# A change to a kernel

A Trainium2 kernel in raw Bass. Each change is traced through the code before it is run; then its result is given, and at the end why.

## The reference

~~~python
import numpy as np
import jax
import jax.numpy as jnp
def _softmax(x, axis=-1):
    return jax.nn.softmax(x, axis=axis)
def _gelu(x):
    return jax.nn.gelu(x, approximate=True)
def _silu(x):
    return jax.nn.silu(x)
def _sigmoid(x):
    return jax.nn.sigmoid(x)
def _layernorm(x, axis=-1, eps=1e-05):
    m = jnp.mean(x, axis=axis, keepdims=True)
    v = jnp.var(x, axis=axis, keepdims=True)
    return (x - m) / jnp.sqrt(v + eps)
def _scatter_add(tgt, idx, src, axis=0):
    return tgt.at[idx].add(src)
def _segment_sum(src, seg, n):
    return jax.ops.segment_sum(src, seg, n)
kernel_name = 'mk_adj_preln_d1_adj_r2_28c775'
def setup_inputs(seed: int=0):
    np.random.seed(seed)
    _w = jnp.asarray
    def _rec_inputs():
        import jax
        import jax.numpy as jnp
        _gk = jax.random.key(seed)
        x = -0.000929 + 1 * jax.random.normal(jax.random.fold_in(_gk, 1), (8192, 128), jnp.float32)
        _a = jax.random.bernoulli(jax.random.fold_in(_gk, 2), 0.000976562, (8192, 8192))
        _af = _a.astype(jnp.float32)
        adj = _af
        return (x, adj)
    x, adj = _rec_inputs()
    def _L0_gnn_setup():
        import jax, jax.numpy as jnp
        import numpy as np
        N, D = (4096, 128)
        EDGE_PROB = 0.005
        COS_EPS = 1e-08
        key = jax.random.key(seed)
        kx, ka = jax.random.split(key)
        x = jax.random.normal(kx, (N, D), dtype=jnp.float32)
        adj = (jax.random.uniform(ka, (N, N)) < EDGE_PROB).astype(jnp.float32)
        return {'t': jnp.float32(0.0), 'x': x, 'adj': adj, 'alpha': jnp.float32(0.5), 'beta': jnp.float32(1.0)}
    _L0_gnn_all = _L0_gnn_setup()
    _L0_gnn_in = {k: v for k, v in _L0_gnn_all.items() if k in ('t', 'alpha', 'beta')}
    del _L0_gnn_all
    return {'x': x, 'adj': adj, 'L0_gnn_t': _L0_gnn_in['t'], 'L0_gnn_alpha': _L0_gnn_in['alpha'], 'L0_gnn_beta': _L0_gnn_in['beta']}
def reference(x, adj, L0_gnn_t, L0_gnn_alpha, L0_gnn_beta):
    import jax
    import jax.numpy as jnp
    def _L0_gnn_ref(t, x, adj, alpha, beta):
        import jax, jax.numpy as jnp
        import numpy as np
        N, D = (4096, 128)
        EDGE_PROB = 0.005
        COS_EPS = 1e-08
        deg = jnp.clip(adj.sum(axis=1), 1.0)
        dis = deg ** (-0.5)
        adj_norm = dis[:, None] * adj * dis[None, :]
        diffusion = adj_norm @ x - x
        norms = jnp.maximum(jnp.linalg.norm(x, axis=-1), COS_EPS)
        sim = x @ x.T / (norms[:, None] * norms[None, :])
        attn = jax.nn.softmax(beta * sim * adj, axis=1)
        attn = jax.lax.stop_gradient(attn)
        return diffusion + jax.nn.sigmoid(alpha) * (attn @ x - x)
    h = jnp.maximum(_layernorm(x, axis=-1), 0.0)
    x = x + _L0_gnn_ref(L0_gnn_t, h, adj, L0_gnn_alpha, L0_gnn_beta)
    return x
_drawn_inputs = setup_inputs
def setup_inputs(seed=0):
    import zlib
    import numpy as np
    out = dict(_drawn_inputs(seed))
    spreads = {}
    factors = {}
    for name, (base, spread) in spreads.items():
        noise = np.random.default_rng([zlib.crc32(name.encode()), seed]).standard_normal(out[name].shape)
        drawn = base * np.exp(spread * noise) if base else spread * noise
        out[name] = jnp.asarray(drawn.astype(out[name].dtype))
    for name, factor in factors.items():
        out[name] = (out[name] * factor).astype(out[name].dtype)
    return out
~~~

## The kernel

This version passes the check below. Parts that the changes do not touch are left out, as marked.

~~~python
import numpy as np
import concourse.bass as bass
from concourse import mybir
P = 128
LN_EPS = 1e-5
COS_EPS = 1e-8
LN_SCALE = 14 * 0.6931471805599453
def gnn_block_kernel(nc, x, adj, alpha, beta, out):
    fp32 = mybir.dt.float32
    fp16 = mybir.dt.float16
    bf16 = mybir.dt.bfloat16
    fp8 = mybir.dt.float8e4
# ... lines 13 to 15 left out
    AX = mybir.AxisListType
    N = x.shape[0]
    TILES = N // P
    CH, Q, W, C, B = 4, 4, 4, 32, 4
    PT = 8
    PW = PT * P
    HALF = 512
    PANELS = TILES // PT
    UNITS = PANELS * TILES
    CHUNKS = PANELS * CH
    BLOCKS = CHUNKS * W
    GW = 16 * P
    HS = P + 2
# ... lines 29 to 45 stand in the diff
    x_again_v = x.rearrange("(p t r) d -> p r t d", t=PT, r=P)
    out_v = out.rearrange("(p t r) d -> p r t d", t=PT, r=P)
    adj_v = adj.rearrange("(p a c) j -> p c a j", a=32, c=C)
    at_dram = nc.dram_tensor("at_scratch", [CHUNKS, P, 4096], u32).ap()
    h_dram = nc.dram_tensor("h_scratch", [N, P], fp32).ap()
    h_v = h_dram.rearrange("(ch q w c b) d -> ch q c w (b d)", ch=CH, q=Q, w=W, c=C, b=B)
# ... lines 52 to 54 left out
    with ctx:
        def sb(name, shape, dt):
            return ctx.enter_context(nc.sbuf_tensor(name, shape, dt))
        def ps(name, shape, dt):
            return ctx.enter_context(nc.psum_tensor(name, shape, dt))
        def sem(name):
            return ctx.enter_context(nc.semaphore(name))
        arena = sb("arena", [P, 4 * 4096], fp32)
        uT_hi = sb("uT_hi", [P, N], fp16)
# ... lines 64 to 67 left out
        asb = sb("asb", [P, TILES, HS], fp32)
        ustage = sb("ustage", [P, 4096], fp32)
        ptmp = sb("ptmp", [P, GW], fp32)
        ident32 = sb("ident32", [P, P], fp32)
        ones32 = sb("ones32", [1, P], fp32)
        same_c = sb("same_c", [P, P], fp32)
        ab_row = sb("ab_row", [1, 2], fp32)
        ab = sb("ab", [P, 2], fp32)
        ebias = sb("ebias", [P, 2], fp32)
        gate = sb("gate", [P, 1], fp32)
        gate_tmp = sb("gate_tmp", [P, 2], fp32)
        neg_1_gate = sb("neg_1_gate", [P, 1], fp32)
        degs = sb("degs", [P, 2 * TILES], fp32)
        dis2 = sb("dis2", [P, 2 * TILES], fp32)
        small = sb("small", [P, 2 * TILES], fp32)
        gz = sb("gz", [P, TILES], fp32)
        mv = sb("mv", [P, TILES, 2], fp32)
# ... lines 85 to 91 stand in the diff
        ssq = sb("ssq", [P, TILES], fp32)
        rnorm = sb("rnorm", [P, TILES], fp32)
        cos_ps = ps("cos_ps", [P, 2, PW], fp32)
        top_ps = ps("top_ps", [P, 4, HALF], fp32)
        ab_ps = top_ps[:, 3, 0:2]
        pairs_ps = top_ps[:, 3, 0:256]
        upper_ps = top_ps[:, 3, 256:512]
# ... lines 99 to 104 stand in the diff
                 for s in range(RS)]
        rows_words = [arena[:, 4096 * (3 - s):4096 * (4 - s)].bitcast(u32).rearrange("p (a l) -> p a l", l=P)
                      for s in range(RS)]
        rows_pairs = [arena[:, 4096 * (3 - s):4096 * (4 - s)].bitcast(mybir.dt.uint16).rearrange("p (r l) -> p r l", l=P)
                      for s in range(RS)]
# ... lines 110 to 120 stand in the diff
        ehi = ustage[:, 0:2048].bitcast(fp16).rearrange("p (s i) -> p s i", s=ES)
        elo = ustage[:, 2048:4096].bitcast(fp16).rearrange("p (s i) -> p s i", s=ES)
        y = [uT_hi[:, :].rearrange("p (s k) -> p s k", k=2 * P), uT_lo[:, :].rearrange("p (s k) -> p s k", k=2 * P)]
        y32 = ptmp[:, :].rearrange("p (g i) -> p g i", g=4)
# ... lines 125 to 127 left out
        slot8 = [s.bitcast(fp8).rearrange("p (w i b) -> p w i b", w=W, b=B) for s in slots]
        slotw = [s.bitcast(u32) for s in slots]
        SL = len(slots)
        hp = ustage[:, 0:2 * PW].rearrange("p (k t d) -> p k t d", k=2, d=P)
        o2 = ptmp[:, :].rearrange("p (k t d) -> p k t d", k=2, d=P)
# ... lines 133 to 140 left out
        x_loaded = [sem(f"x_loaded{g}") for g in range(CH)]
        vec_chain = sem("vec_chain")
        var_ready = sem("var_ready")
        std_ready = sem("std_ready")
        ln_ready = sem("ln_ready")
        relu_done = sem("relu_done")
        hvar_ready = sem("hvar_ready")
        norm_root = sem("norm_root")
        rnorm_ready = sem("rnorm_ready")
        acc_added = sem("acc_added")
        place_ready = sem("place_ready")
        deg_moved = sem("deg_moved")
        deg_in_place = sem("deg_in_place")
# ... lines 154 to 159 stand in the diff
        h_kept = [sem(f"h_kept{g}") for g in range(CH)]
        rows_loaded = [sem(f"rows_loaded{s}") for s in range(RS)]
        rows_summed = sem("rows_summed")
        upper_ready = sem("upper_ready")
# ... lines 164 to 174 left out
        acc_copied = sem("acc_copied")
# ... lines 176 to 189 left out
        def _(sp):
# ... lines 191 to 195 left out
            def keep_h(g):
                sp.wait_ge(relu_done, 16 * (g + 1))
                for q in range(Q):
                    sp.dma_start(h_v[g, q], x_st[C * q:C * (q + 1), 16 * g:16 * (g + 1), :].rearrange("c (w b) d -> c w (b d)", b=B)
                                 ).then_inc(h_kept[g], 16)
# ... lines 201 to 204 left out
            for g in range(2, CH):
                for q in range(Q):
                    load_x(g, q)
            keep_h(0)
            keep_h(1)
            def h_stored(half):
                sp.wait_ge(h_kept[2 * half], 16 * Q)
                sp.wait_ge(h_kept[2 * half + 1], 16 * Q)
            for m in range(BLOCKS):
# ... lines 214 to 221 stand in the diff
                    h_stored(half)
                    for g in range(2):
                        for q in range(Q):
                            sp.dma_start(h_again[half][C * q:C * (q + 1), 16 * g:16 * (g + 1), :].rearrange("c (w b) d -> c w (b d)", b=B),
                                         h_v[2 * half + g, q]).then_inc(h_back[half], 16)
            sp.wait_ge(rows_summed, 8 * CHUNKS)
            for w in range(W):
                sp.wait_ge(at_stored[w], 16 * CHUNKS)
            for k in range(CHUNKS):
                if k == 1:
                    sp.wait_ge(x_done, UNITS)
                elif k == 2:
                    sp.wait_ge(elo_done, UNITS)
                elif k >= 3 and k < SL:
                    sp.wait_ge(y_scaled, 8 * (k - 2))
                if k >= SL:
                    before = k - SL
                    if before % CH == CH - 1:
                        sp.wait_ge(tiles_done, PT // 2 * (before // CH + 1))
                    else:
                        sp.wait_ge(at_used, (CH - 1) * (before // CH) + before % CH + 1)
                sp.dma_start(slotw[k % SL], at_dram[ORDER.index((k // CH, k % CH))]).then_inc(at_loaded[k % SL], 16)
        @block.gpsimd
        def _(pool):
# ... lines 246 to 252 left out
            def load_rows(k, part):
                panel, ch = ORDER[k]
                q, half = part // 2, part % 2
                of = slice(16 * half, 16 * (half + 1))
                pool.dma_start(rows8[k % RS][C * q:C * (q + 1), of, :],
                               adj_v[panel][:, of, 2048 * ch + 512 * q:2048 * ch + 512 * (q + 1)]).then_inc(rows_loaded[k % RS], 16)
            pool.wait_ge(x_loaded[0], 16 * Q)
            for k in range(RS):
                for part in range(8):
                    load_rows(k, part)
            def tail_of_h(four):
                tiles = slice(4 * four, 4 * (four + 1))
                pool.wait_ge(hhi_ready, four // 2 + 1)
                nc.gpsimd.tensor_tensor(hlo[:, tiles, :], x_st[:, tiles, :], h1[:, tiles, 0:P], ALU.subtract).then_inc(hlo_ready, 1)
            for four in range(4):
                tail_of_h(four)
            def rest(n):
                pool.wait_ge(ef_done, n + 1)
                if n >= ES:
# ... lines 272 to 279 stand in the diff
                    tail_of_h(tails[n])
                for k in range(RS, CHUNKS):
                    part = n - first_unit(k)
                    if 0 <= part < 8:
                        if part == 0:
                            pool.wait_ge(rows_summed, 8 * (k - RS + 1))
                            pool.wait_ge(at_ready, W * (k - RS + 1))
                        load_rows(k, part)
        @block.scalar
        def _(act):
            for g in range(2):
                for q in range(2, Q):
                    act.dma_start(x_st[C * q:C * (q + 1), 16 * g:16 * (g + 1), :].rearrange("c (w b) d -> c w (b d)", b=B),
                                  x_v[g, q]).then_inc(x_loaded[g], 16)
            act.wait_ge(ab_copied, 1)
            nc.scalar.activation(gate_tmp[:, 0:1], ab[:, 0:1], ACT.Exp, scale=-1.0).then_inc(alpha_exp, 1)
# ... lines 296 to 307 stand in the diff
            def ssq_root(g):
                of = slice(16 * g, 16 * (g + 1))
                act.wait_ge(hvar_ready, g + 1)
                rough_root(vb[:, of], ssq[:, of]).then_inc(norm_root, 1)
            def head_of_h(hb):
                act.wait_ge(relu_done, 8 * (hb + 1))
                nc.scalar.activation(h1[:, 8 * hb:8 * (hb + 1), 0:P], x_st[:, 8 * hb:8 * (hb + 1), :], ACT.Copy).then_inc(hhi_ready, 1)
            def second_unit_rows():
                act.wait_ge(rnorm_ready, 1)
                for s in range(8, 16):
                    last = nc.scalar.activation(unit[1][:, s - 8, :], x_st[:, s, :], ACT.Copy, scale=rnorm[:, s:s + 1])
                last.then_inc(u1_ready, 1)
            var_root(0)
            relu(0, 0, 16)
            var_root(1)
            ssq_root(0)
            second_unit_rows()
            head_of_h(0)
            head_of_h(1)
            relu(1, 0, 16)
# ... lines 328 to 335 stand in the diff
                    act.wait_ge(u_ready, 2 * groups - 1)
                t0 = panel * PT
                for k, n in ((0, 3), (1, 3), (2, 2)):
# ... lines 339 to 349 stand in the diff
                nc.scalar.activation(ehi[:, n % ES, :], xm[:, n % XS, :], ACT.Exp, bias=ebias[:, 0:1],
                                     scale=ab[:, 1:2]).then_inc(ehi_done, 1)
                if n >= XS:
# ... lines 353 to 368 stand in the diff
            def load_base(panel):
                act.dma_start(hp[:, panel % 2, :, :], h_again_v[panel]).then_inc(base_loaded[panel % 2], 16)
                act.dma_start(o2[:, panel % 2, :, :], x_again_v[panel]).then_inc(base_loaded[panel % 2], 16)
            act.wait_ge(dis_ready, 1)
            for g in range(FOURS):
# ... lines 374 to 377 left out
                for t in range(4):
                    s = g * 4 + t
                    last = nc.scalar.activation(y32[:, g % 4, t * P:(t + 1) * P], h_again[s // 32][:, s % 32, :], ACT.Copy,
# ... lines 381 to 386 left out
            for panel in range(PANELS):
                for half in range(2):
                    act.wait_ge(out_ready, 2 * panel + half + 1)
                    of = slice(4 * half, 4 * (half + 1))
                    act.dma_start(out_v[panel][:, of, :], o2[:, panel % 2, of, :]).then_inc(out_stored[panel % 2], 16)
                if panel + 2 < PANELS:
                    act.wait_ge(out_stored[panel % 2], 16 * 2 * (panel // 2 + 1))
                    load_base(panel + 2)
            for s in range(2):
                act.wait_ge(out_stored[s], 16 * 2 * (PANELS // 2))
        @block.vector
        def _(dve):
            chain = [0]
            def link(ins):
                chain[0] += 1
                ins.then_inc(vec_chain, 1)
                dve.wait_ge(vec_chain, chain[0])
            def refine_root(value, root, tmp, to):
                for step in range(3):
                    link(nc.vector.scalar_tensor_tensor(out=tmp, in0=value, scalar=-0.5, in1=root, op0=ALU.mult, op1=ALU.mult))
                    link(nc.vector.tensor_tensor(tmp, tmp, root, ALU.mult))
                    last = nc.vector.scalar_tensor_tensor(out=root if step < 2 else to, in0=tmp, scalar=1.5, in1=root,
# ... lines 409 to 416 left out
            nc.vector.tensor_copy(same_c[:, 3 * C:4 * C], same_c[:, 0:C]).then_inc(same_ready, 1)
# ... lines 418 to 420 left out
            nc.vector.tensor_scalar(ebias[:, 0:1], ebias[:, 1:2], LN_SCALE, None, ALU.add).then_inc(ab_copied, 1)
# ... lines 422 to 424 left out
            nc.vector.tensor_scalar(neg_1_gate[:, :], gate[:, :], -1.0, -1.0, ALU.mult, ALU.add).then_inc(scalars_ready, 1)
            def stats_of_x(g, first, last):
                dve.wait_ge(x_loaded[g], 16 * Q)
                for s in range(first, last):
                    ins = nc.vector.bn_stats(out=stats[:, s, :], in_=x_st[:, 16 * g + s, :])
                link(ins)
            def mean_var(g):
                for s in range(16):
                    ins = nc.vector.bn_aggr(out=mv[:, 16 * g + s, :], in_=stats[:, s, :])
                return ins
            def early_var(g):
                of = slice(16 * g, 16 * (g + 1))
                link(mean_var(g))
                nc.vector.tensor_scalar(va[:, of], mv[:, of, 1], LN_EPS, None, ALU.add).then_inc(var_ready, 1)
            def early_shift(g):
                of = slice(16 * g, 16 * (g + 1))
                dve.wait_ge(std_ready, g + 1)
                link(refine_root(va[:, of], vb[:, of], vc[:, of], rstd[:, of]))
                nc.vector.scalar_tensor_tensor(out=shift[:, of], in0=mv[:, of, 0], scalar=-1.0, in1=rstd[:, of],
                                               op0=ALU.mult, op1=ALU.mult).then_inc(ln_ready, 1)
            def stats_of_h(g, first, last):
                dve.wait_ge(relu_done, 16 * g + last)
# ... lines 447 to 462 stand in the diff
                refine_root(ssq[:, of], vb[:, of], vc[:, of], rnorm[:, of]).then_inc(rnorm_ready, 1)
            def late_step(value, root, tmp, to, step):
                near = late_ps[:, 0:value.shape[-1]]
                if step == 0:
                    link(nc.vector.tensor_copy(near, root))
                link(nc.vector.scalar_tensor_tensor(out=tmp, in0=value, scalar=-0.5, in1=near, op0=ALU.mult, op1=ALU.mult))
# ... lines 469 to 493 stand in the diff
                    dve.wait_ge(norm_root, g + 1)
                late_step(ssq[:, of], vb[:, of], vc[:, of], rnorm[:, of], step)
            def first_unit_rows():
                dve.wait_ge(rnorm_ready, 1)
                nc.vector.tensor_tensor(unit[0], x_st[:, 0:8, :], rnorm[:, 0:8].unsqueeze(2).to_broadcast([P, 8, P]),
                                        ALU.mult).then_inc(u_ready, 1)
            def late_unit_rows(hb):
# ... lines 501 to 514 stand in the diff
            early_shift(0)
            stats_of_x(1, 0, 16)
# ... lines 517 to 523 stand in the diff
            copy_uT(0, 0)
            copy_uT(1, 1)
            def turn(m):
                k, w = m // W, m % W
                if w == 0:
                    dve.wait_ge(rows_loaded[k % RS], 16 * 8 * (k // RS + 1))
                if m >= W:
                    dve.wait_ge(x_done, B * (m - W + 1))
                    dve.wait_ge(at_stored[w], 16 * k)
                nc.vector.transpose(at_words[:, w, :].rearrange("p (a r) -> p a r", r=32),
                                    rows_words[k % RS][:, :, 32 * w:32 * (w + 1)]).then_inc(at_ready, 1)
            def sum_rows(k, part):
                if part == 0:
                    dve.wait_ge(rows_loaded[k % RS], 16 * 8 * (k // RS + 1))
                of = slice(64 * (k % 4) + 8 * part, 64 * (k % 4) + 8 * (part + 1))
                nc.vector.tensor_reduce(out=pairs_ps[:, of], in_=rows_pairs[k % RS][:, 8 * part:8 * (part + 1), :],
                                        axis=AX.X, op=ALU.add).then_inc(rows_summed, 1)
            def sum_bytes(batch):
                dve.wait_ge(rows_summed, 8 * 4 * (batch + 1))
                link(nc.vector.tensor_scalar(upper_ps, pairs_ps, 1.0 / PAIR, MAGIC - 1.0 / 1024, ALU.mult, ALU.add))
                link(nc.vector.tensor_scalar(upper, upper_ps, MAGIC, 255.0 * EIGHT, ALU.subtract, ALU.mult))
# ... lines 545 to 553 stand in the diff
                    last = nc.vector.tensor_reduce(out=rowsums[:, col:col + 32], in_=part, axis=AX.XY, op=ALU.add)
                last.then_inc(rowsums_ready, 1)
            def make_place():
                spread = ident32[:, :].rearrange("k (c b) -> k b c", b=B)
                for q in range(Q):
                    nc.vector.tensor_copy(place[:, :, q, :], spread).then_inc(place_ready, 1)
            def add_acc(run):
                panel, _, behind = RUNS[run]
                dve.wait_ge(attn_done, 16 * behind)
                dve.wait_ge(acc_copied, panel + 1)
                t0 = panel * PT
                for k, n in ((0, 3), (1, 3), (2, 2)):
                    of = slice(t0 + 3 * k, t0 + 3 * k + n)
                    last = nc.vector.tensor_tensor(asb[:, of, 0:P + 1], top_ps[:, k, 0:n * HS].rearrange("p (t d) -> p t d", d=HS)[:, :, 0:P + 1],
                                                   asb[:, of, 0:P + 1], ALU.add)
                last.then_inc(acc_added, 1)
            def clip_deg():
                dve.wait_ge(deg_done, 1)
                for k in range(4):
                    on = slice(C * k, C * (k + 1))
                    nc.vector.tensor_scalar(degs[on, TILES:2 * TILES], deg_ps[on, :, k],
                                            1.0 / EIGHT, 1.0, ALU.mult, ALU.max).then_inc(deg_ready, 1)
            def move_deg():
                dve.wait_ge(deg_moved, 1)
                for q in range(Q):
                    on = slice(C * q, C * (q + 1))
                    nc.vector.tensor_copy(degs[on, 0:TILES].rearrange("p (ch w b) -> p b ch w", ch=CH, w=W), deg_at[on, q]).then_inc(deg_in_place, 1)
            def masked(n):
                m = n // B
                dve.wait_ge(at_ready, m + 1)
                dve.wait_ge(cos_done, n + 1)
                if n >= XS:
# ... lines 586 to 634 stand in the diff
                    clip_deg()
                if n == UNITS - 3:
                    move_deg()
            dve.wait_ge(deg_root, 1)
            refine_root(degs[:, :], dis2[:, :], small[:, :], dis2[:, :]).then_inc(dis_ready, 1)
            for g in range(FOURS):
# ... lines 641 to 643 left out
                link(nc.vector.tensor_copy(yg[:, :, 0:P], y32g))
                nc.vector.tensor_tensor(yg[:, :, P:2 * P], y32g, yg[:, :, 0:P], ALU.subtract).then_inc(y_ready, 1)
            dve.wait_ge(acc_copied, PANELS)
            link(nc.vector.reciprocal(vc[:, :], asb[:, :, P]))
            link(nc.vector.tensor_scalar(gz[:, :], vc[:, :], gate[:, 0:1], None, ALU.mult))
            for panel in range(PANELS):
                o = o2[:, panel % 2, :, :]
                dve.wait_ge(base_loaded[panel % 2], 16 * 2 * (panel // 2 + 1))
                link(nc.vector.scalar_tensor_tensor(out=o, in0=hp[:, panel % 2, :, :], scalar=neg_1_gate[:, 0:1], in1=o,
                                                    op0=ALU.mult, op1=ALU.add))
                for t in range(PT):
                    u = panel * PT + t
                    last = nc.vector.scalar_tensor_tensor(out=o[:, t, :], in0=asb[:, u, 0:P], scalar=gz[:, u:u + 1],
                                                          in1=o[:, t, :], op0=ALU.mult, op1=ALU.add)
                link(last)
                for bank in range(PT // 2):
                    two = (2 * bank, 2 * bank + 1)
                    dve.wait_ge(tiles_done, PT // 2 * panel + bank + 1)
                    for part in range(2):
                        for t in two:
                            last = nc.vector.scalar_tensor_tensor(out=o[:, t, :], in0=acc2[panel % 2][:, t, part * P:(part + 1) * P],
# ... lines 665 to 672 left out
        def _(pe):
# ... lines 674 to 677 left out
            def transposed(hb, slot):
                if hb == 1:
                    pe.wait_ge(u1_ready, 1)
                else:
                    pe.wait_ge(u_ready, max(hb, 1))
# ... lines 683 to 685 left out
                last.then_inc(uT_done, 1)
            def own(uT, s):
                return uT[:, :].rearrange("d (x y b) -> d x b y", y=P, b=B)[:, s // B, s % B]
            def columns(uT, panel, half):
                ch, q = panel // 2, 2 * (panel % 2) + half
                return uT[:, :].rearrange("d (ch w q z) -> d ch q w z", ch=CH, w=W, q=Q)[:, ch, q]
            def cosines(n):
                panel, ch = ORDER[n // 16]
                s = 16 * ch + n % 16
                if n in AHEAD:
                    pe.wait_ge(x_done, n)
                elif n - 1 in AHEAD:
# ... lines 698 to 704 stand in the diff
                        last = nc.tensor.matmul(cos_ps[:, slot_of(n), q * HALF:(q + 1) * HALF].rearrange("p (w z) -> p w z", w=W),
                                                own(mine, s), columns(src, panel, q),
                                                start=(m == 0), stop=(m == 2), skip_group_check=True)
                last.then_inc(cos_done, 1)
            def degrees():
# ... lines 710 to 716 stand in the diff
                pe.wait_ge(deg_ready, 4)
                for b in range(B):
                    last = nc.tensor.matmul(top_ps[:, 3, 256 + TILES * b:256 + TILES * (b + 1)],
                                            place[:, b].rearrange("k q c -> k (q c)"), degs[:, TILES:2 * TILES],
                                            start=(b == 0), stop=True, skip_group_check=True)
                last.then_inc(deg_moved, 1)
            def sums(n):
                run = RUN_OF[n // 16]
# ... lines 725 to 742 stand in the diff
                    head = ehi[:, n % ES, t * P:(t + 1) * P]
                    tail = elo[:, n % ES, t * P:(t + 1) * P]
                    nc.tensor.matmul(top_ps[:, bank, col:col + P + 1], head, h1[:, s, 0:P + 1],
                                     start=(first and t % 3 == 0), stop=final, skip_group_check=True)
                    nc.tensor.matmul(top_ps[:, bank, col:col + P], head, hlo[:, s, :],
                                     start=False, stop=final, skip_group_check=True)
                    last = nc.tensor.matmul(top_ps[:, bank, col:col + P + 1], tail, h1[:, s, 0:P + 1],
                                            start=False, stop=final, skip_group_check=True)
                last.then_inc(attn_done, 1)
            pe.wait_ge(relu_done, 16)
            for k in range(WARM):
# ... lines 754 to 764 left out
            for k in range(CHUNKS):
                panel, ch = k // CH, k % CH
                if k == 0:
                    pe.wait_ge(x_done, UNITS)
                if panel == 1 and ch == 0:
                    pe.wait_ge(acc_copied, PANELS)
                if panel >= 2 and ch == 0:
                    pe.wait_ge(out_ready, 2 * (panel - 1))
# ... lines 773 to 778 left out
                if ch < CH - 1:
                    for j in range(16):
                        if panel == 0 and j % 4 == 0:
                            pe.wait_ge(y_ready, 4 * ch + j // 4 + 1)
# ... lines 783 to 809 left out
~~~

## The check

Each version is built for the chip and then run in the instruction-level simulator with its race detector on. The run must end, and the outputs must be finite and agree with the reference within bounds. A version can fail by a data race, a semaphore race, a deadlock, NaN or inf, wrong values, a read of memory that it has not written, or a refusal by the build. The simulator fills memory that was never written with NaN and refuses most reads of bytes that still belong to an earlier tile.

## Change 1, to the kernel above

~~~diff
--- before.py
+++ after.py
@@ -29,17 +29,20 @@
     XS, ES = 2, 4
     HB = TILES // 8
     READY = 2
-    WARM = 40
+    WARM = 24
     LAG = 3
     RS = 3
     EIGHT = 56
     PAIR = 256 * EIGHT
     FOURS = TILES // 4
     MAGIC = 1.5 * 2.0 ** 23
-    AHEAD = {18: 2, 22: 3, 56: 4, 60: 5, 73: 6, 77: 7}
-    ORDER = [(0, 0), (1, 0), (1, 1), (0, 1), (0, 2), (0, 3), (1, 2), (1, 3)] + [(p, ch) for p in range(2, PANELS) for ch in range(CH)]
-    RUNS = [(0, 0, 1), (1, 1, 3), (0, 3, 6), (1, 6, 8)] + [(p, CH * p, CH * (p + 1)) for p in range(2, PANELS)]
+    AHEAD = {22: 2, 30: 3, 66: 4, 78: 5, 98: 6, 106: 7}
+    ORDER = [(0, 0), (1, 0), (1, 1), (2, 1), (2, 0), (0, 1), (0, 2), (0, 3), (1, 2), (1, 3), (2, 2), (2, 3)]
+    ORDER += [(p, ch) for p in range(3, PANELS) for ch in range(CH)]
+    RUNS = [(0, 0, 1), (1, 1, 3), (2, 3, 5), (0, 5, 8), (1, 8, 10), (2, 10, 12)] + [(p, CH * p, CH * (p + 1)) for p in range(3, PANELS)]
+    ADDED = (3, 4, 5)
     RUN_OF = {k: r for r, (p, k0, k1) in enumerate(RUNS) for k in range(k0, k1)}
+    SUM_UNITS = [n for n in range(8, UNITS) if n % B in (0, 3) and n != 72 or n % B == 2 and 142 <= n < 182][:8 * CHUNKS]
     def slot_of(n):
         return (n + sum(1 for m in AHEAD if m <= n)) % 2
     x_v = x.rearrange("(ch q w c b) d -> ch q c w (b d)", ch=CH, q=Q, w=W, c=C, b=B)
@@ -85,7 +88,6 @@
         va = sb("va", [P, TILES], fp32)
         vb = sb("vb", [P, TILES], fp32)
         vc = sb("vc", [P, TILES], fp32)
-        hv = sb("hv", [P, TILES, 2], fp32)
         bits_bias = sb("bits_bias", [P, 1], fp32)
         rstd = sb("rstd", [P, TILES], fp32)
         shift = sb("shift", [P, TILES], fp32)
@@ -99,6 +101,7 @@
         deg_ps = top_ps[:, 3, 0:256].rearrange("p (t k) -> p t k", k=4)
         deg_at = top_ps[:, 3, 256:512].rearrange("p (b ch q w) -> p q b ch w", b=B, ch=CH, q=Q)
         late_ps = top_ps[:, 3, 256:512]
+        hstats = late_ps[:, 64:160].rearrange("p (s k) -> p s k", k=6)
         at_words = arena[:, 0:4096].bitcast(u32).rearrange("p (w i) -> p w i", w=W)
         at8 = arena[:, 0:4096].bitcast(fp8).rearrange("p (w i b) -> p w i b", w=W, b=B)
         rows8 = [arena[:, 4096 * (3 - s):4096 * (4 - s)].bitcast(fp8).rearrange("p (a l) -> p a l", l=HALF)
@@ -110,11 +113,11 @@
         x_st = asb[:, :, :].rearrange("p s d -> p (s d)")[:, P:P + N].rearrange("p (s d) -> p s d", d=P)
         unit = [xe[:, PW * hb:PW * (hb + 1)] for hb in range(READY)] + [ptmp[:, PW:2 * PW]] * (HB - READY)
         unit = [u.rearrange("p (s d) -> p s d", d=P) for u in unit]
-        rowsums = ptmp[:, 0:320]
-        upper = ptmp[:, 320:576]
-        bytesums = ptmp[:, 576:832]
-        stats = ptmp[:, 832:928].rearrange("p (s k) -> p s k", k=6)
-        hstats = ptmp[:, 928:1024].rearrange("p (s k) -> p s k", k=6)
+        rowsums = ptmp[:, 0:384]
+        upper = ptmp[:, 384:640]
+        bytesums = ptmp[:, 640:896]
+        stats = ptmp[:, 896:992].rearrange("p (s k) -> p s k", k=6)
+        hmeans = ptmp[:, 992:1024].rearrange("p (s k) -> p s k", k=2)
         place = ptmp[:, 1024:1536].rearrange("k (b q c) -> k b q c", b=B, q=Q)
         xm = xe[:, 0:2 * PW].rearrange("p (s i) -> p s i", s=XS)
         ef = xe[:, 2 * PW:4 * PW].rearrange("p (s i) -> p s i", s=XS)
@@ -154,6 +157,7 @@
         u_ready = sem("u_ready")
         u1_ready = sem("u1_ready")
         uT_done = sem("uT_done")
+        uT_hi_copied = sem("uT_hi_copied")
         uT_copied = sem("uT_copied")
         hhi_ready = sem("hhi_ready")
         hlo_ready = sem("hlo_ready")
@@ -214,8 +218,8 @@
                 w = m % W
                 sp.wait_ge(at_ready, m + 1)
                 sp.dma_start(at_dram[m // W, :, 1024 * w:1024 * (w + 1)], at_words[:, w, :]).then_inc(at_stored[w], 16)
-                if m in (13, 16):
-                    keep_h(2 if m == 13 else 3)
+                if m in (14, 21):
+                    keep_h(2 if m == 14 else 3)
                 if m // W in (CHUNKS - 3, CHUNKS - 2) and w == W - 1:
                     half = m // W - (CHUNKS - 3)
                     sp.wait_ge(rows_summed, 8 * (m // W + 1))
@@ -272,8 +276,8 @@
                     pool.wait_ge(attn_done, n - ES + 1)
                 nc.gpsimd.tensor_tensor(elo[:, n % ES, :], ef[:, n % XS, :], ehi[:, n % ES, :], ALU.subtract).then_inc(elo_done, 1)
             def first_unit(k):
-                return 16 * (k - RS) + (18 if k < 13 else 13)
-            tails = {7: 4, 9: 5, 11: 6, 13: 7, 48: 8, 50: 9, 52: 10, 54: 11, 64: 12, 66: 13, 68: 14, 70: 15}
+                return max(16 * (k - RS) + 13, SUM_UNITS[8 * (k - RS) + 7] + 1)
+            tails = {7: 4, 9: 5, 11: 6, 13: 7, 44: 8, 47: 9, 54: 10, 57: 11, 70: 12, 73: 13, 80: 14, 83: 15}
             for n in range(UNITS):
                 rest(n)
                 if n in tails:
@@ -296,12 +300,12 @@
             def rough_root(root, value):
                 half = 0.5 * 0.6931471805599453
                 return nc.scalar.activation(root, value.bitcast(mybir.dt.int32), ACT.Exp, scale=-half / 2 ** 23, bias=bits_bias[:, 0:1])
-            def var_root(g, groups=1):
-                of = slice(16 * g, 16 * (g + groups))
+            def var_root(g):
+                of = slice(16 * g, 16 * (g + 1))
                 act.wait_ge(var_ready, g + 1)
                 rough_root(vb[:, of], va[:, of]).then_inc(std_ready, 1)
             def relu(g, first, last):
-                act.wait_ge(ln_ready, min(g, 2) + 1)
+                act.wait_ge(ln_ready, g + 1)
                 for s in range(16 * g + first, 16 * g + last):
                     nc.scalar.activation(x_st[:, s, :], x_st[:, s, :], ACT.Relu, scale=rstd[:, s:s + 1],
                                          bias=shift[:, s:s + 1]).then_inc(relu_done, 1)
@@ -328,8 +332,8 @@
             def copy_acc(run):
                 panel, _, behind = RUNS[run]
                 act.wait_ge(attn_done, 16 * behind)
-                if run in (0, 4):
-                    groups = 1 if run == 0 else CH
+                if run in (0, 2, 6):
+                    groups = {0: 1, 2: 2, 6: CH}[run]
                     for g in range(groups):
                         act.wait_ge(h_kept[g], 16 * Q)
                     act.wait_ge(hlo_ready, 4 * groups)
@@ -339,11 +343,16 @@
                     last = nc.scalar.activation(asb[:, t0 + 3 * k:t0 + 3 * k + n, 0:P + 1],
                                                 top_ps[:, k, 0:n * HS].rearrange("p (t d) -> p t d", d=HS)[:, :, 0:P + 1], ACT.Copy)
                 last.then_inc(acc_copied, 1)
+            def copy_head(hb, slot):
+                act.wait_ge(uT_done, hb + 1)
+                nc.scalar.activation(uT_hi[:, PW * hb:PW * (hb + 1)], cos_ps[:, slot, :], ACT.Copy).then_inc(uT_hi_copied, 1)
             act.wait_ge(scalars_ready, 1)
             for n in range(UNITS):
                 run = RUN_OF[(n - LAG) // 16] if n >= LAG else 0
-                if n >= 16 and n - LAG + 1 == 16 * RUNS[run][2] and run not in (2, 3):
+                if n >= 16 and n - LAG + 1 == 16 * RUNS[run][2] and run not in ADDED:
                     copy_acc(run)
+                if n in AHEAD:
+                    copy_head(AHEAD[n], (slot_of(n) + 1) % 2)
                 act.wait_ge(x_done, n + 1)
                 if n >= ES:
                     act.wait_ge(attn_done, n - ES + 1)
@@ -353,16 +362,16 @@
                     act.wait_ge(elo_done, n - XS + 1)
                 nc.scalar.activation(ef[:, n % XS, :], xm[:, n % XS, :], ACT.Exp, bias=ebias[:, 0:1],
                                      scale=ab[:, 1:2]).then_inc(ef_done, 1)
-                if n in (3, 5, 45, 47, 61, 63):
-                    head_of_h({3: 2, 5: 3, 45: 4, 47: 5, 61: 6, 63: 7}[n])
-                elif n in (11, 49, 66):
-                    ssq_root({11: 1, 49: 2, 66: 3}[n])
-                elif n == 24:
-                    var_root(2, 2)
-                if 29 <= n < 45:
-                    relu(2, n - 29, n - 28)
-                elif 45 <= n < 61:
-                    relu(3, n - 45, n - 44)
+                if n in (3, 5, 39, 51, 64, 76):
+                    head_of_h({3: 2, 5: 3, 39: 4, 51: 5, 64: 6, 76: 7}[n])
+                elif n in (7, 55, 87):
+                    ssq_root({7: 1, 55: 2, 87: 3}[n])
+                elif n in (17, 39):
+                    var_root({17: 2, 39: 3}[n])
+                if 25 <= n < 49 and n % 3 != 0:
+                    relu(2, (n - 25) * 2 // 3, (n - 25) * 2 // 3 + 1)
+                elif 52 <= n < 76 and n % 3 != 0:
+                    relu(3, (n - 52) * 2 // 3, (n - 52) * 2 // 3 + 1)
                 if n == UNITS - 2:
                     act.wait_ge(deg_in_place, Q)
                     rough_root(dis2[:, :], degs[:, :]).then_inc(deg_root, 1)
@@ -447,16 +456,16 @@
                 for s in range(first, last):
                     ins = nc.vector.bn_stats(out=hstats[:, s, :], in_=x_st[:, 16 * g + s, :])
                 link(ins)
-            def mean_var_of_h(g):
-                for s in range(16):
-                    ins = nc.vector.bn_aggr(out=hv[:, 16 * g + s, :], in_=hstats[:, s, :])
-                return ins
-            def early_square_sums(g):
-                of = slice(16 * g, 16 * (g + 1))
-                link(mean_var_of_h(g))
-                link(nc.vector.tensor_tensor(ssq[:, of], hv[:, of, 0], hv[:, of, 0], ALU.mult))
-                link(nc.vector.tensor_tensor(ssq[:, of], ssq[:, of], hv[:, of, 1], ALU.add))
-                nc.vector.tensor_scalar(ssq[:, of], ssq[:, of], float(P), COS_EPS * COS_EPS, ALU.mult, ALU.max).then_inc(hvar_ready, 1)
+            def square_sums(g):
+                of = slice(16 * g, 16 * (g + 1))
+                halves = hstats.rearrange("p s (k m) -> p s k m", m=3)
+                link(nc.vector.tensor_copy(hmeans, halves[:, :, :, 1]))
+                link(nc.vector.tensor_tensor(hmeans, halves[:, :, :, 1], hmeans, ALU.mult))
+                link(nc.vector.scalar_tensor_tensor(out=hmeans, in0=hmeans, scalar=P / 2.0, in1=halves[:, :, :, 2],
+                                                    op0=ALU.mult, op1=ALU.add))
+                link(nc.vector.tensor_reduce(out=late_ps[:, 0:16], in_=hmeans, axis=AX.X, op=ALU.add))
+                nc.vector.tensor_scalar(ssq[:, of], late_ps[:, 0:16], COS_EPS * COS_EPS, None, ALU.max).then_inc(hvar_ready, 1)
+                dve.wait_ge(hvar_ready, g + 1)
             def early_norms(g):
                 of = slice(16 * g, 16 * (g + 1))
                 dve.wait_ge(norm_root, g + 1)
@@ -469,25 +478,23 @@
                 link(nc.vector.tensor_tensor(tmp, tmp, near, ALU.mult))
                 link(nc.vector.scalar_tensor_tensor(out=near if step < 2 else to, in0=tmp, scalar=1.5, in1=near,
                                                     op0=ALU.add, op1=ALU.mult))
-            def late_scale(step):
-                of = slice(32, TILES)
+            def late_var(g):
+                of = slice(16 * g, 16 * (g + 1))
+                link(mean_var(g))
+                link(nc.vector.tensor_copy(late_ps[:, 0:16], mv[:, of, 1]))
+                nc.vector.tensor_scalar(va[:, of], late_ps[:, 0:16], LN_EPS, None, ALU.add).then_inc(var_ready, 1)
+                dve.wait_ge(var_ready, g + 1)
+            def late_scale(g, step):
+                of = slice(16 * g, 16 * (g + 1))
                 if step == 0:
-                    dve.wait_ge(std_ready, 3)
-                if step < 3:
-                    late_step(va[:, of], vb[:, of], vc[:, of], rstd[:, of], step)
-                else:
-                    link(nc.vector.tensor_copy(late_ps[:, 0:32], rstd[:, of]))
-                    nc.vector.scalar_tensor_tensor(out=shift[:, of], in0=mv[:, of, 0], scalar=-1.0, in1=late_ps[:, 0:32],
-                                                   op0=ALU.mult, op1=ALU.mult).then_inc(ln_ready, 1)
-                    dve.wait_ge(ln_ready, 3)
-            def late_square_sums(g):
-                of = slice(16 * g, 16 * (g + 1))
-                both = late_ps[:, 32:64].rearrange("p (s k) -> p s k", k=2)
-                link(nc.vector.tensor_copy(both, hv[:, of, :]))
-                link(nc.vector.tensor_tensor(vc[:, of], hv[:, of, 0], both[:, :, 0], ALU.mult))
-                link(nc.vector.tensor_tensor(both[:, :, 0], vc[:, of], both[:, :, 1], ALU.add))
-                nc.vector.tensor_scalar(ssq[:, of], both[:, :, 0], float(P), COS_EPS * COS_EPS, ALU.mult, ALU.max).then_inc(hvar_ready, 1)
-                dve.wait_ge(hvar_ready, g + 1)
+                    dve.wait_ge(std_ready, g + 1)
+                late_step(va[:, of], vb[:, of], vc[:, of], rstd[:, of], step)
+            def late_shift(g):
+                of = slice(16 * g, 16 * (g + 1))
+                link(nc.vector.tensor_copy(late_ps[:, 0:16], rstd[:, of]))
+                nc.vector.scalar_tensor_tensor(out=shift[:, of], in0=mv[:, of, 0], scalar=-1.0, in1=late_ps[:, 0:16],
+                                               op0=ALU.mult, op1=ALU.mult).then_inc(ln_ready, 1)
+                dve.wait_ge(ln_ready, g + 1)
             def late_norms(g, step):
                 of = slice(16 * g, 16 * (g + 1))
                 if step == 0:
@@ -501,14 +508,17 @@
                 of = slice(8 * hb, 8 * (hb + 1))
                 if hb > READY:
                     dve.wait_ge(uT_done, hb)
-                link(nc.vector.tensor_copy(late_ps[:, 64:72], rnorm[:, of]))
-                nc.vector.tensor_tensor(unit[hb], x_st[:, of, :], late_ps[:, 64:72].unsqueeze(2).to_broadcast([P, 8, P]),
+                link(nc.vector.tensor_copy(late_ps[:, 16:24], rnorm[:, of]))
+                nc.vector.tensor_tensor(unit[hb], x_st[:, of, :], late_ps[:, 16:24].unsqueeze(2).to_broadcast([P, 8, P]),
                                         ALU.mult).then_inc(u_ready, 1)
                 dve.wait_ge(u_ready, hb)
             def copy_uT(hb, slot):
                 dve.wait_ge(uT_done, hb + 1)
                 of = slice(PW * hb, PW * (hb + 1))
-                link(nc.vector.tensor_copy(uT_hi[:, of], cos_ps[:, slot, :]))
+                if hb < READY:
+                    link(nc.vector.tensor_copy(uT_hi[:, of], cos_ps[:, slot, :]))
+                else:
+                    dve.wait_ge(uT_hi_copied, hb - READY + 1)
                 nc.vector.tensor_tensor(uT_lo[:, of], cos_ps[:, slot, :], uT_hi[:, of], ALU.subtract).then_inc(uT_copied, 1)
             stats_of_x(0, 0, 16)
             early_var(0)
@@ -517,7 +527,7 @@
             early_var(1)
             for four in range(4):
                 stats_of_h(0, 4 * four, 4 * (four + 1))
-            early_square_sums(0)
+            square_sums(0)
             early_norms(0)
             first_unit_rows()
             early_shift(1)
@@ -545,9 +555,11 @@
                 link(nc.vector.tensor_tensor(bytesums, pairs_ps, upper, ALU.subtract))
                 chunks = bytesums.rearrange("p (k a h) -> p a k h", k=4, h=2)
                 if batch == 0:
-                    parts = [(0, chunks[:, :, 0:4:3, :]), (32, chunks[:, :, 1:3, :])]
+                    parts = [(0, chunks[:, :, 0:1, :]), (32, chunks[:, :, 1:3, :]), (64, chunks[:, :, 3:4, :])]
                 elif batch == 1:
-                    parts = [(256, chunks[:, :, 0:2, :]), (288, chunks[:, :, 2:4, :])]
+                    parts = [(320, chunks[:, :, 0:1, :]), (256, chunks[:, :, 1:4, :])]
+                elif batch == 2:
+                    parts = [(288, chunks[:, :, 0:2, :]), (352, chunks[:, :, 2:4, :])]
                 else:
                     parts = [(32 * batch, chunks)]
                 for col, part in parts:
@@ -586,49 +598,48 @@
                     dve.wait_ge(ef_done, n - XS + 1)
                 nc.vector.tensor_tensor(xm[:, n % XS, :], cos_ps[:, slot_of(n), :], at8[:, m % W, :, n % B], ALU.mult).then_inc(x_done, 1)
             turn(0)
-            piece = 0
+            XSTATS = {6: (2, 0, 4), 7: (2, 4, 9), 8: (2, 9, 10), 9: (2, 10, 11), 11: (2, 11, 12), 12: (2, 12, 13), 13: (2, 13, 14),
+                      14: (2, 14, 16), 24: (3, 0, 1), 25: (3, 1, 2), 27: (3, 2, 3), 28: (3, 3, 4), 29: (3, 4, 5), 31: (3, 5, 6),
+                      32: (3, 6, 7), 33: (3, 7, 8), 34: (3, 8, 13), 35: (3, 13, 14), 36: (3, 14, 15), 37: (3, 15, 16)}
+            HSTATS = {0: (1, 0, 4), 2: (1, 4, 8), 3: (1, 8, 12), 4: (1, 12, 16),
+                      46: (2, 0, 5), 47: (2, 5, 6), 48: (2, 6, 7), 49: (2, 7, 8), 50: (2, 8, 13), 51: (2, 13, 14), 52: (2, 14, 15), 53: (2, 15, 16),
+                      75: (3, 0, 1), 76: (3, 1, 2), 77: (3, 2, 3), 79: (3, 3, 4), 80: (3, 4, 5), 81: (3, 5, 6), 82: (3, 6, 11),
+                      83: (3, 11, 12), 84: (3, 12, 13), 85: (3, 13, 15), 86: (3, 15, 16)}
             for n in range(UNITS):
                 if n in AHEAD:
                     copy_uT(AHEAD[n], (slot_of(n) + 1) % 2)
                 masked(n)
-                if n in (16 * RUNS[2][2] + LAG - 1, 16 * RUNS[3][2] + LAG - 1):
-                    add_acc(2 if n < 16 * RUNS[3][2] else 3)
+                for run in ADDED:
+                    if n == 16 * RUNS[run][2] + LAG - 1:
+                        add_acc(run)
                 if n % B == 1 and n // B + 1 < BLOCKS:
                     turn(n // B + 1)
-                elif (n % B in (0, 3) or n in (134, 138, 142, 146, 150)) and piece < 8 * CHUNKS:
+                elif n in SUM_UNITS:
+                    piece = SUM_UNITS.index(n)
                     sum_rows(piece // 8, piece % 8)
-                    piece += 1
-                if 1 <= n < 9:
-                    stats_of_h(1, 2 * n - 2, 2 * n)
-                elif 31 <= n < 47:
-                    stats_of_h(2, n - 31, n - 30)
-                elif 48 <= n < 64:
-                    stats_of_h(3, n - 48, n - 47)
-                if 6 <= n < 22:
-                    g, o = 2 + (n - 6) // 8, (n - 6) % 8
-                    stats_of_x(g, 2 * o, 2 * (o + 1))
-                    if o == 7:
-                        link(mean_var(g))
-                if n in (9, 47, 64):
-                    link(mean_var_of_h({9: 1, 47: 2, 64: 3}[n]))
-                elif n in (10, 48, 65):
-                    late_square_sums({10: 1, 48: 2, 65: 3}[n])
-                elif n in (12, 13, 14):
-                    late_norms(1, n - 12)
-                elif n in (50, 51, 52):
-                    late_norms(2, n - 50)
-                elif n in (67, 68, 69):
-                    late_norms(3, n - 67)
-                elif n == 23:
-                    nc.vector.tensor_scalar(va[:, 32:TILES], mv[:, 32:TILES, 1], LN_EPS, None, ALU.add).then_inc(var_ready, 1)
-                elif n in (25, 26, 27, 28):
-                    late_scale(n - 25)
-                elif n in (15, 19, 53, 57, 70, 74):
-                    late_unit_rows({15: 2, 19: 3, 53: 4, 57: 5, 70: 6, 74: 7}[n])
-                elif n == 100:
+                if n in XSTATS:
+                    stats_of_x(*XSTATS[n])
+                if n in HSTATS:
+                    stats_of_h(*HSTATS[n])
+                if n in (15, 38):
+                    late_var(2 if n == 15 else 3)
+                elif n in (19, 20, 21, 41, 42, 43):
+                    late_scale(2 if n < 30 else 3, (n - 19) % 22)
+                elif n in (23, 45):
+                    late_shift(2 if n == 23 else 3)
+                elif n in (6, 54, 86):
+                    square_sums({6: 1, 54: 2, 86: 3}[n])
+                elif n in (10, 58, 90):
+                    for step in range(2):
+                        late_norms({10: 1, 58: 2, 90: 3}[n], step)
+                elif n in (14, 61, 93):
+                    late_norms({14: 1, 61: 2, 93: 3}[n], 2)
+                elif n in (18, 26, 62, 70, 94, 102):
+                    late_unit_rows({18: 2, 26: 3, 62: 4, 70: 5, 94: 6, 102: 7}[n])
+                elif n == 130:
                     make_place()
-                if n in (TILES - 1, 2 * TILES - 1):
-                    sum_bytes(n // TILES)
+                if n in (74, 138):
+                    sum_bytes(n // TILES - 1)
                 elif n % TILES == TILES - 10 and n > 2 * TILES:
                     sum_bytes(n // TILES)
                 if n == UNITS - 6:
@@ -698,7 +709,7 @@
                     pe.wait_ge(uT_copied, AHEAD[n - 1] + 1)
                 elif n >= 2:
                     pe.wait_ge(x_done, n - 1)
-                if panel < 2 and n % 8 == 0:
+                if panel < 3 and n % 8 == 0:
                     pe.wait_ge(uT_copied, max(s // 8 + 1, 2))
                 for m, (mine, src) in enumerate(((uT_hi, uT_hi), (uT_hi, uT_lo), (uT_lo, uT_hi))):
                     for q in range(2):
@@ -710,7 +721,8 @@
                 pe.wait_ge(same_ready, 1)
                 pe.wait_ge(rowsums_ready, PANELS)
                 nc.tensor.matmul(top_ps[:, 3, 0:256], same_c[:, :], rowsums[:, 0:256], start=True, stop=False, skip_group_check=True)
-                nc.tensor.matmul(top_ps[:, 3, 0:TILES], same_c[:, :], rowsums[:, 256:320], start=False, stop=True,
+                nc.tensor.matmul(top_ps[:, 3, 0:96], same_c[:, :], rowsums[:, 256:352], start=False, stop=False, skip_group_check=True)
+                nc.tensor.matmul(top_ps[:, 3, 64:96], same_c[:, :], rowsums[:, 352:384], start=False, stop=True,
                                  skip_group_check=True).then_inc(deg_done, 1)
             def degrees_to_tiles():
                 pe.wait_ge(place_ready, Q)
@@ -725,18 +737,18 @@
                 panel, k0, k1 = RUNS[run]
                 s = 16 * ORDER[n // 16][1] + n % 16
                 first, final = n == 16 * k0, n == 16 * k1 - 1
-                if first and run in (1, 2):
+                if first and 0 < run <= ADDED[0]:
                     pe.wait_ge(acc_copied, run)
-                elif first and run in (3, 4):
-                    pe.wait_ge(acc_added, run - 2)
+                elif first and run and run - 1 in ADDED:
+                    pe.wait_ge(acc_added, run - len(ADDED))
                 elif first and run:
-                    pe.wait_ge(acc_copied, run - 2)
+                    pe.wait_ge(acc_copied, run - len(ADDED))
                 if n == UNITS - 9:
                     degrees()
                 if n == UNITS - 7:
                     degrees_to_tiles()
                 pe.wait_ge(elo_done, n + 1)
-                if panel < 2 and n % 4 == 0:
+                if panel < 3 and n % 4 == 0:
                     pe.wait_ge(hlo_ready, s // 4 + 1)
                 for t in range(PT):
                     bank, col = t // 3, t % 3 * HS
~~~

### Trace

1. Hunks in order.
- Constants: `WARM` 24, new `AHEAD`, `ORDER`, `RUNS`, `ADDED`, `SUM_UNITS`.
- `hv` is dropped. `hstats` moves to `late_ps[:, 64:160]` (PSUM bank 3).
- ptmp is re-cut: rowsums 0:384, upper 384:640, bytesums 640:896, stats 896:992, hmeans 992:1024.
- New semaphore `uT_hi_copied`.
- SP `keep_h` moves to m = 14 and 21. Pool gets new `first_unit` and `tails`.
- ACT: per-group `var_root` and `relu`, new `copy_acc` conditions, `copy_head`, new relu schedule.
- DVE: `square_sums`, `late_var`, `late_scale`, `late_shift`, `late_ps[:, 16:24]` for the unit rows, shared `copy_uT`, new `parts`, XSTATS and HSTATS.
- PE: `panel < 3`, three degree matmuls, run waits by `ADDED`.

2. Counts: TILES 64, CHUNKS 32, UNITS 512. ORDER has 12 + 20 = 32 entries. RUNS has 6 + 5 = 11 entries. Panels 0, 1 and 2 are each visited in two runs, the second ones being 3, 4 and 5, which matches `ADDED`.

3. Does `sum_bytes` meet complete pieces?
- Batch 0: units 8, 11, ..., 68, 71 give 32 pieces. Unit 72 is excluded and `sum_bytes(0)` runs at 74; piece 32 comes at 75.
- Batch 1: 75 to 136, then the call at 138.
- Batch 2: 139 and 140, plus ten triples 142 to 180, make 32, then the call at 182.
- Batch 3: 183 to 244, call at 246. Batch 7 ends at 500, call at 502.
The counts agree, and `rowsums_ready` reaches 8.

4. Degree columns. Batch 0 holds panels 0, 1, 1, 2, written to columns 0, 32, 64. Batch 1 holds 2, 0, 0, 0, written to 320 and 256. Batch 2 holds 1, 1, 2, 2, written to 288 and 352. The matmul of 256:352 into 0:96 adds 256 to panel 0, 288 to panel 1 and 320 to panel 2; 352:384 then goes to 64:96, panel 2. The sums are complete.

5. Are the new PSUM operands legal? `tensor_tensor(hmeans, halves[:, :, :, 1], hmeans, ...)` has one PSUM input, and so does the `scalar_tensor_tensor`. The Trainium skill's PSUM page allows VectorE one tensor input from PSUM and 4-byte writes; everything here is fp32. `late_var` copies mv to PSUM and reads it back behind a `link`.

6. Lifetime of late_ps. `upper_ps` covers all of it, at 74, 138, 182 and later. hstats is live in 0–6, 46–54 and 75–86. The near columns 0:16 are live in 10–14, 19–21, 41–43, 58–61 and 90–93. Columns 16:24 are used within one call. Nothing overlaps. `hstats` for group 0 is now written in bank 3 near the warm-up matmuls after `pe.wait_ge(relu_done, 16)`; their destination is left out, so nothing is concluded.

7. `late_scale` steps: (19, 20, 21) gives 0, 1, 2, and (41 − 19) % 22 = 0, then 1, 2. `var_ready` is 3 after unit 15; ACT's `var_root(2)` at 17 supplies `std_ready` 3 before DVE 19. Group 3: 38, 39, 41. `late_shift` at 23 and 45 gives `ln_ready` 3 and 4, and relu starts at 25 and 52. No cycle is seen.

8. `copy_head` for hb 2 at unit 22 gives `uT_hi_copied` 1, and DVE waits for `hb - READY + 1` = 1. Both engines visit this at n = 22, before the masked product and before ACT's `x_done` wait. PE needs `u_ready` 2 from DVE unit 18, which precedes it. DVE's subtraction follows ACT's read of the slot through that semaphore, so the bank is not touched by both at once.

9. The relu schedule: which tiles does it visit? `if 25 <= n < 49 and n % 3 != 0: relu(2, (n - 25) * 2 // 3, ...)`.
- n = 25: 0.
- n = 26: 2 // 3 = 0.
- n = 27: would be 1, but 27 % 3 == 0, so it is skipped.
- n = 28: 6 // 3 = 2.
- n = 29: 8 // 3 = 2.
- n = 31 and 32: 4 and 4.
- n = 37 and 38: 8 and 8.
- n = 46 and 47: 14 and 14.
Sixteen calls are made, but they visit each even offset twice and never an odd one.

10. Is group 3 the same? n = 52: 0; 53: 2 // 3 = 0; 54 is skipped; 55: 2; 56: 2; the last, 73 and 74: 14 and 14. It has the same defect.

11. Consequences. `relu_done` still reaches 48 and 64, so every waiter proceeds. Tiles 33, 35, ..., 63 keep raw x in `x_st`, with negative entries. Tiles 32, 34, ..., 62 are normalised twice with the first `rstd` and `shift`. `ssq`, `h1`, hlo, `h_dram` and the unit rows take these values, so finite wrong values are certain if the run ends.

12. Is the second in-place relu ordered after the first? At n = 25 ACT writes `x_st[:, 32, :]` with `.then_inc(relu_done, 1)`; at n = 26 ACT reads and rewrites the same tile. Inside `relu` the only wait is `act.wait_ge(ln_ready, g + 1)`, already met. Unit 26's printed waits are `x_done` 27, `attn_done` 23 and an `elo_done` count. `x_done` 27 follows `ef_done` 25, which ACT raised in unit 24, before the relu of unit 25. The pool and PE waits follow no later ACT work. None of them observes `relu_done` 33.

13. Can program order on ACT close it? The DVE page's note on same-engine read-after-write reports that ScalarE too read an operand stale without a semaphore, though one intervening op removed staleness on the DVE. Here two exponentials intervene, so real staleness is doubtful. The kernel itself treats such pairs as needing a semaphore: `head_of_h` has ACT wait for `relu_done` before reading ACT's own relu output. A detector working from semaphores finds tile 32 read and written with nothing ordering it.

14. Remaining place: `first_unit(k)` is one past the last piece of chunk k − RS, so the pool's refill wait is for pieces already scheduled. Closed by `SUM_UNITS[8 * (k - RS) + 7] + 1`.

15. Ranking. The double relu on tile 32 at unit 26 is met early and has no semaphore between the two accesses; the wrong values of step 11 appear only at the final comparison. The forecast is a data race report first, with wrong values as the result should the detector accept ScalarE's program order.

Verdict before the run: it fails with a data race (chance of passing: 3 in 100).

### Result

The version failed with a data race.

~~~text
RaceCondition: Single-core race (core 0)
READ(asb) without proper synchronization with prior op WRITE(asb) which is Activation instruction #111, but this READ is only synchronized with Activation instructions through #108.
Prior Instruction I-2526 : ACT Activation wait:S[ln_ready]>=3 out=[dt.float32@asb_set+4224:[[8320, 128], [1, 128]]] in=[dt.float32@asb_set+4224:[[8320, 128], [1, 128]], dt.float32@shift_set+32:[[64, 128], [1, 1]], dt.float32@rstd_set+32:[[64, 128], [1, 1]], 0] func=ActivationFunctionType.Relu  update:S[relu_done]++1
Current Instruction I-2533 : ACT Activation wait:S[ln_ready]>=3 out=[dt.float32@asb_set+4224:[[8320, 128], [1, 128]]] in=[dt.float32@asb_set+4224:[[8320, 128], [1, 128]], dt.float32@shift_set+32:[[64, 128], [1, 1]], dt.float32@rstd_set+32:[[64, 128], [1, 1]], 0] func=ActivationFunctionType.Relu  update:S[relu_done]++1
~~~

## Trying a fix

Steps 9 and 12 found this, and step 10 its twin. I-2526 (Activation #111) and I-2533 are the relus of units 25 and 26, both on tile 32 (`asb_set+4224`, `shift_set+32`), while I-2533 is synchronized only through #108. Both groups need offsets 0 to 15 once each.

~~~diff
--- before.py
+++ after.py
@@ -370,7 +370,7 @@
                     var_root({17: 2, 39: 3}[n])
                 if 25 <= n < 49 and n % 3 != 0:
-                    relu(2, (n - 25) * 2 // 3, (n - 25) * 2 // 3 + 1)
+                    relu(2, n - 25 - (n - 25) // 3, n - 24 - (n - 25) // 3)
                 elif 52 <= n < 76 and n % 3 != 0:
-                    relu(3, (n - 52) * 2 // 3, (n - 52) * 2 // 3 + 1)
+                    relu(3, n - 52 - (n - 52) // 3, n - 51 - (n - 52) // 3)
                 if n == UNITS - 2:
                     act.wait_ge(deg_in_place, Q)
~~~

Units 25, 26, 28, 29 now give offsets 0, 1, 2, 3, and unit 47 gives 15; units 52 to 74 do the same. Each tile is rewritten once, in the order that `relu_done` counts, so the waits of `stats_of_h`, `head_of_h` and `keep_h` cover the right tiles. No count or space changes. The recounted runs, slots and degree columns agree. What remains is a fault in later units or left-out lines that the early stop hid. Chance of passing: 85 in 100.

The patched version deadlocked.

~~~text
DeadlockException: Deadlock detected!
simulate(): machine quiescent with 44 timeline(s) still parked — deadlock:
  core 0 I-102: parked on SemWait { wait: SyncWait { sync_type: semaphore, id: 141, ant_name: Some("at_ready"), wait_mode: sem_ge_imm, wait_value: Some(13), wait_reg: None }, receive_overhead_ns: 0 }
  core 0 I-10475: parked on DeviceAcquire { device: Engine { engine: PE, component: WAIT_STAGE }, role: OTHER, parts: DeviceParts { mask: 65535, mode: 0 } }
  core 0 I-10475: parked on SemWait { wait: SyncWait { sync_type: semaphore, id: 147, ant_name: Some("x_done"), wait_mode: sem_ge_imm, wait_value: Some(43), wait_reg: None }, receive_overhead_ns: 29 }
  core 0 I-10476: parked on DeviceAcquire { device: Engine { engine: PE, component: WAIT_STAGE }, role: OTHER, parts: DeviceParts { mask: 65535, mode: 0 } }
[cut]
~~~

### A second try, on top of the first

The first cause was right: its race is gone and a fault it hid shows. The message, which is cut, has PE at `x_done` 43, so the masked product of unit 42 never came; `at_ready` 13 is SP's wait for `turn(12)`, due at unit 45. Between lies DVE's `late_scale(3, 0)` of unit 41, which waits for `std_ready` 4. That increment belongs to `var_root(3)`, but the change put 39 both in the `head_of_h` tuple and in `elif n in (17, 39)`. At 39 the first branch wins, so `std_ready` stops at 3, which step 7 overlooked. The repair must run both calls. A separate `if` does so and keeps the schedule; moving a unit number would alter it. In the other printed `elif` chains no two unit lists share a number.

~~~diff
--- before.py
+++ after.py
@@ -367,5 +367,5 @@
                 elif n in (7, 55, 87):
                     ssq_root({7: 1, 55: 2, 87: 3}[n])
-                elif n in (17, 39):
+                if n in (17, 39):
                     var_root({17: 2, 39: 3}[n])
                 if 25 <= n < 49 and n % 3 != 0:
~~~

At unit 39 ACT runs `head_of_h(4)`, whose `relu_done` 40 was reached at unit 35, then `var_root(3)`, whose `var_ready` 4 comes from DVE unit 38. That gives `std_ready` 4 before unit 41, and DVE's products up to 41 need nothing later from ACT than `ef_done` 40, raised before both calls. Unit 17 behaves as before. The remaining risk is a fault after unit 42, where neither run has yet reached. Chance of passing: 85 in 100.

The patched version passed the check.

The pass, not repeated on a chip, confirms both cures together: each late tile is visited once, and `var_root(3)` runs beside `head_of_h(4)` at unit 39. The separate `if` was tested only on top of the new offsets. Nothing of the change is given up and no wait is added. No other printed place shows either slip, and no try guessed at left-out lines.

## Why change 1 failed

The first message gives the rule: on ACT too, a read of what an earlier ACT instruction wrote needs a wait or an explicit drain that covers that write. Before the change, `relu(2, n - 29, n - 28)` and `relu(3, n - 45, n - 44)` named each tile once, so no such wait was needed between two relus.

A chip would not finish this version, because DVE's wait for `std_ready` 4 is never met. If only that were mended, the arithmetic would do harm whatever the timing: odd late tiles would stay raw and even ones would be normalised twice (neither was run).

The second rule is Python's: an `elif` is tested only where the conditions before it were false. Before the change `var_root(2, 2)` stood at unit 24, which no earlier branch of its chain held, and served both late groups.

The trace in hindsight. Steps 9 and 12 decided it: offset 0 at both n = 25 and n = 26, with no wait that covers the first write.

Step 7 is false in "Group 3: 38, 39, 41": `var_root(3)` is not called at 39. There is indeed no cycle, but the increment is missing, so the wait of DVE unit 41 can never be met, as the run after the first patch bore out. The `ln_ready` 4 that step 7 expects from unit 45 is therefore never raised either.

Step 11 is false in "`relu_done` still reaches 48 and 64, so every waiter proceeds": ACT stops at unit 42, after 12 calls of group 2, at 44.

Step 15's fallback of "wrong values" is false too: without the race report that version would hang, as the first try did with only the offsets mended.

Step 14 is false as worded: `first_unit(k)` is a `max`, and from k = 13 on `16 * (k - RS) + 13` is the larger term (173 against 171 at k = 13). Its conclusion stands, since the refill then starts even later than one past the last piece.

The first result settles step 13: the detector does not accept ACT's program order here. Step 6's doubt about warm-up and bank 3 rested on left-out lines; those lines are the same in the patched version, which passed.

To carry over. When in-place work is spread over loop units by an integer formula, list the index for consecutive units and check that each tile comes exactly once. When unit lists feed an if/elif chain, check that no unit stands in two of its branches where both calls are meant to run.
